# A change to a kernel

A Trainium2 kernel in raw Bass. Each change is traced through the code before it is run; then its result is given, and at the end why.

## The inputs

The reference program's inputs, by name, type and shape:

~~~text
x: float32 [2, 64, 1024]
ctx_4096: float32 [2, 1024, 1024]
L0_xattn_x1_scale: float32 [1]
L0_xattn_x1_zp: float32 [1]
L0_xattn_x2_scale: float32 [1]
L0_xattn_x2_zp: float32 [1]
L0_attn_Wq: float32 [1024, 1024]
L0_attn_Wk: float32 [256, 1024]
L0_attn_Wv: float32 [256, 1024]
L0_attn_Wo: float32 [1024, 1024]
L0_ffn_qweight: int8 [1024, 1024]
L0_ffn_scales: float32 [1024]
L0_ffn_bias: float32 [1024]
L0_ffn_lora_A: float32 [16, 1024]
L0_ffn_lora_B: float32 [1024, 16]
~~~

## The kernel

This version passes the check below.

~~~python
from contextlib import ExitStack
import concourse.bass as bass
from concourse import mybir
P = 128
B, T, E = 2, 64, 1024
KT = E // P
HALF = 512
HKV, DH = 8, 32
A, R = 2, 4
G = 4
LORA_R = 16
LORA_SCALE = 2.0
EPS = 1e-5
QSHIFT = 128.0
UNITS = B * KT
LOADS = [(u, 2) for u in range(0, UNITS - 2, 2)] + [(UNITS - 2, 1), (UNITS - 1, 1)]
V_EARLY = 5
WARM_1, WARM_3, WARM_4 = 10, 4, 10
F32 = mybir.dt.float32
BF16 = mybir.dt.bfloat16
U8 = mybir.dt.uint8
I8 = mybir.dt.int8
ALU = mybir.AluOpType
ACT = mybir.ActivationFunctionType
AX = mybir.AxisListType
def unit(u):
    return (u // 2) % B, (u // 4) * 2 + u % 2
C_ID, C_COS, C_SIN, C_MASK = 0, P, P + DH, P + 2 * DH
C_ALL = P + 2 * DH + T
S1, S2, Z1, Z2 = range(4)
def build(nc, x, ctx_in, params, consts, wkvT, wqT, woT, qwT, aT, bT, bias, scales, out):
    with ExitStack() as es:
        def sb(name, shape, dt):
            return es.enter_context(nc.sbuf_tensor(name, shape, dt))
        def sem(name):
            return es.enter_context(nc.semaphore(name))
        bank = [es.enter_context(nc.psum_tensor(f"bank{i}", [P, HALF], F32)) for i in range(8)]
        raw = sb("raw", [P, UNITS * E], F32)
        ctx_u8 = sb("ctx_u8", [P, UNITS, E], U8)
        ctxq = sb("ctxq", [P, UNITS * E], BF16)
        wq = sb("wq", [P, KT, E], F32)
        wkv = sb("wkv", [P, KT, HALF], F32)
        cst = sb("cst", [P, C_ALL], F32)
        par = sb("par", [P, 4], F32)
        sc = sb("sc", [P, 8], F32)
        xs = sb("xs", [P, E], F32)
        x0r = sb("x0r", [P, E], F32)
        x1 = sb("x1", [P, E], F32)
        x2 = sb("x2", [P, E], F32)
        nrm = sb("nrm", [P, E], F32)
        nT = sb("nT", [P, KT, P], F32)
        y_u8 = sb("y_u8", [P, E], U8)
        q1 = sb("q1", [P, E], BF16)
        q1T = sb("q1T", [P, KT, P], BF16)
        onesb = sb("onesb", [P, T], BF16)
        identb = sb("identb", [P, P], BF16)
        maskb = sb("maskb", [P, G * A, T], BF16)
        stats = sb("stats", [P, 2, 6], F32)
        mv = sb("mv", [P, 2], F32)
        halfsum = sb("halfsum", [P, 3, 2], F32)
        mean = sb("mean", [P, 3], F32)
        sqsum = sb("sqsum", [P, 3], F32)
        rs = sb("rs", [P, 3, 5], F32)
        rot_tab = sb("rot_tab", [P, 2 * DH], F32)
        rowsum = sb("rowsum", [P, 2], F32)
        warm = sb("warm", [P, 1], F32)
        kr = sb("kr", [P, A * R * DH], F32)
        v_tok = sb("v_tok", [P, A * R * DH], F32)
        v2 = sb("v2", [P, B, R * DH], F32)
        kT = sb("kT", [P, A, P], F32)
        rmax = sb("rmax", [P, R, 8], F32)
        rsum = sb("rsum", [P, R, 8], F32)
        rinv = sb("rinv", [P, R, 8], F32)
        cU = x0r[:, :].rearrange("p (a t) -> p a t", a=A)
        rinvX = sb("rinvX", [P, A, HALF], F32)
        lora = sb("lora", [3 * LORA_R, P], F32)
        bT3 = sb("bT3", [3 * LORA_R, E], F32)
        aTs = sb("aTs", [P, KT, LORA_R], F32)
        aTr = sb("aTr", [P, KT, LORA_R], F32)
        aT3 = sb("aT3", [P, KT, 3 * LORA_R], BF16)
        wo = raw[:, 0:8 * E].rearrange("p (k n) -> p k n", k=KT)
        late = raw[:, 8 * E:16 * E]
        qw_words = late[:, 0:2 * E].bitcast(mybir.dt.int32).rearrange("p (k n) -> p k n", k=KT)
        qw8 = late[:, 0:2 * E].bitcast(I8).rearrange("p (k n) -> p k n", k=KT)
        qwb = late[:, 2 * E:6 * E].bitcast(BF16).rearrange("p (k n) -> p k n", k=KT)
        scl = late[:, 6 * E:7 * E]
        bia = late[:, 7 * E:8 * E]
        att = ctxq[:, :].bitcast(F32)
        sS = att[:, 0:2048].rearrange("p (r c t) -> p r c t", r=R, c=8)
        eS = att[:, 2048:4096].rearrange("p (r c t) -> p r c t", r=R, c=8)
        pT = att[:, 4096:6144].rearrange("p (r i t) -> p r i t", r=R, i=G)
        qr = att[:, 6144:7168]
        rot = att[:, 7168:8192]
        tail = ctx_u8[:, :, :].rearrange("p u n -> p (u n)")
        qT = tail[:, 0:4 * E].bitcast(F32).rearrange("p (k t) -> p k t", k=KT)
        cT = tail[:, 4 * E:8 * E].bitcast(F32).rearrange("p (k t) -> p k t", k=KT)
        n_hi, n_mid, n_lo = (tail[:, (8 + 2 * j) * E:(10 + 2 * j) * E].bitcast(BF16)
                             .rearrange("p (k t) -> p k t", k=KT) for j in range(3))
        n_res = qT
        outs = sS[:, 0:2].rearrange("p r c t -> p (r c t)")
        sq_out = rot
        ident = cst[:, C_ID:C_ID + P]
        cos, sin = rot_tab[:, 0:DH], rot_tab[:, DH:2 * DH]
        XT = [bank[0], bank[1]]
        XP, XS = [bank[2], bank[3]], [bank[4], bank[5]]
        QP, KP, VP = [bank[7], bank[6]], bank[5], bank[4]
        KTP, QTP = bank[3], [bank[0], bank[1]]
        SCO = [bank[7], bank[6], bank[2], bank[5]]
        PTP = [bank[0], bank[1], bank[3], bank[4]]
        CTP, RIP = [bank[7], bank[6]], [bank[0], bank[1]]
        WOP = [bank[2], bank[5]]
        FFP = [bank[3], bank[4]]
        LDP = bank[7]
        LUP = [bank[6], bank[2]]
        s_par, s_cst, s_x = sem("par_loaded"), sem("cst_loaded"), sem("x_loaded")
        s_ctx = [sem(f"ctx{c}_loaded") for c in range(len(LOADS))]
        s_wq = [sem(f"wq{c}_loaded") for c in range(4)]
        s_wkv = [sem(f"wkv{c}_loaded") for c in range(2)]
        s_wo = [sem(f"wo{c}_loaded") for c in range(4)]
        s_qw, s_scl, s_bia = sem("qw_loaded"), sem("scales_loaded"), sem("bias_loaded")
        s_aT, s_bT = sem("aT_loaded"), sem("bT_loaded")
        s_vdup, s_out = sem("v2_ready"), sem("out_stored")
        s_warm = sem("warm_ready")
        s_sc = sem("scalars_step")
        s_cb = sem("bf16_constants_ready")
        s_ones = sem("ones_ready")
        s_bn = sem("bn_stats_done")
        s_mv = sem("mean_var_ready")
        s_var = sem("variance_ready")
        s_sd = sem("deviation_ready")
        s_nw = sem("newton_step")
        s_n0 = sem("x_normed")
        s_y = sem("q1_rounded")
        s_q1 = sem("q1_ready")
        s_row = sem("rowconst_ready")
        s_x0r = sem("x0r_ready")
        s_q1t = sem("q1_transposed")
        s_q1T = sem("q1T_ready")
        s_u8 = sem("ctx_rounded")
        s_cq = sem("ctxq_ready")
        s_cqv = sem("ctxq_last_half_ready")
        s_xs = sem("column_sums_done")
        s_xp = sem("cross_product_done")
        s_x1a = sem("x1_partial")
        s_x1 = sem("x1_ready")
        s_mean = sem("mean_ready")
        s_cen = sem("centred")
        s_nt = sem("norm_transposed")
        s_nTa = sem("nT_first_half_ready")
        s_nTb = sem("nT_second_half_ready")
        s_sq = sem("squares_summed")
        s_tab = sem("rotation_tables_ready")
        s_q = sem("q_done")
        s_k = sem("k_done")
        s_v = sem("v_done")
        s_vt = sem("v_tok_ready")
        s_rp = sem("rotation_products")
        s_rk = sem("rotated")
        s_qt = sem("q_transposed")
        s_qT = sem("qT_ready")
        s_kt = sem("k_transposed")
        s_kT = sem("kT_ready")
        s_s = sem("scores_done")
        s_max = sem("rowmax_ready")
        s_sub = sem("scores_shifted")
        s_exp = sem("exp_ready")
        s_pt = sem("exp_transposed")
        s_pT = sem("pT_ready")
        s_c = sem("attention_done")
        s_sum = sem("rowsum_ready")
        s_inv = sem("rinv_ready")
        s_rX = sem("rinvX_ready")
        s_rt = sem("rinv_transposed")
        s_cU = sem("cU_ready")
        s_cT = sem("cT_ready")
        s_o = sem("wo_done")
        s_x2 = sem("x2_ready")
        s_x2b = sem("x2_plus_bias")
        s_qwb = sem("qwb_ready")
        s_a3 = sem("aT_split_step")
        s_hi, s_res, s_mid, s_lo = (sem(n) for n in ("n_hi_ready", "n_res_ready", "n_mid_ready", "n_lo_ready"))
        s_ld, s_ldc, s_lu = sem("lora_down_done"), sem("lora_ready"), sem("lora_up_done")
        s_xl, s_ff, s_t, s_fin = sem("x2_plus_product"), sem("ffn_done"), sem("scaled_ready"), sem("final_ready")
        block = es.enter_context(nc.Block())
        def halves():
            return [(h, slice(h * HALF, (h + 1) * HALF)) for h in range(2)]
        @block.sync
        def _(sp):
            sp.dma_start(xs[:, :], x).then_inc(s_x, 16)
            for c, (u0, n) in enumerate(LOADS):
                b, k = unit(u0)
                src = ctx_in[b].rearrange("(k p) n -> p k n", p=P)[:, k:k + n, :]
                dst = raw[:, u0 * E:(u0 + n) * E].rearrange("p (k n) -> p k n", k=n)
                sp.dma_start(dst, src).then_inc(s_ctx[c], 16)
            wq_v = wqT.rearrange("(k p) n -> p k n", p=P)
            for c in range(4):
                h, kk = divmod(c, 2)
                ks, ns = slice(4 * kk, 4 * kk + 4), slice(h * HALF, (h + 1) * HALF)
                sp.dma_start(wq[:, ks, ns], wq_v[:, ks, ns]).then_inc(s_wq[c], 16)
            wkv_v = wkvT.rearrange("(k p) n -> p k n", p=P)
            for c in range(2):
                sp.dma_start(wkv[:, 4 * c:4 * c + 4, :], wkv_v[:, 4 * c:4 * c + 4, :]).then_inc(s_wkv[c], 16)
            sp.dma_start(aTs[:, :, :], aT.rearrange("p (k n) -> p k n", k=KT)).then_inc(s_aT, 16)
            wo_v = woT.rearrange("(k p) n -> p k n", p=P)
            sp.wait_ge(s_u8, UNITS + 1)
            for c in range(4):
                sp.dma_start(wo[:, 2 * c:2 * c + 2, :], wo_v[:, 2 * c:2 * c + 2, :]).then_inc(s_wo[c], 16)
            sp.dma_start(qw_words, qwT.rearrange("(k p) n -> p k n", p=P)).then_inc(s_qw, 16)
            sp.dma_start(bia, bias.partition_broadcast(P)).then_inc(s_bia, 16)
            for j in range(3):
                sp.dma_start(bT3[j * LORA_R:(j + 1) * LORA_R, :], bT).then_inc(s_bT, 16)
            sp.dma_start(scl, scales.partition_broadcast(P)).then_inc(s_scl, 16)
            sp.wait_ge(s_vt, 1)
            for b in range(B):
                for a in range(A):
                    sp.dma_start(v2[a * T:(a + 1) * T, b, :],
                                 v_tok[b * T:(b + 1) * T, a * P:(a + 1) * P]).then_inc(s_vdup, 16)
            for h, cols in halves():
                sp.wait_ge(s_fin, h + 1)
                sp.dma_start(out[:, cols], outs[:, cols]).then_inc(s_out, 16)
            sp.wait_ge(s_out, 32)
        @block.scalar
        def _(act):
            act.dma_start(par[:, :], params).then_inc(s_par, 16)
            act.dma_start(cst[:, :], consts).then_inc(s_cst, 16)
            def deviation(i):
                act.wait_ge(s_var, i + 1)
                nc.scalar.activation(rs[:, i, 1:2], rs[:, i, 0:1], ACT.Sqrt).then_inc(s_sd, 1)
            def squares(i):
                act.wait_ge(s_cen, 2 * i)
                nc.scalar.activation(sq_out, nrm[:, :], ACT.Square, accum_out=sqsum[:, i:i + 1]).then_inc(s_sq, 1)
            def widen(u):
                act.wait_ge(s_u8, u + 1)
                nc.scalar.activation(ctxq[:, u * E:(u + 1) * E], ctx_u8[:, u, :], ACT.Copy,
                                     bias=-QSHIFT).then_inc(s_cq, 1)
            act.wait_ge(s_warm, 1)
            nc.scalar.activation(warm[:, :], warm[:, :], ACT.Sqrt).then_inc(s_warm, 1)
            deviation(0)
            act.wait_ge(s_y, 1)
            nc.scalar.activation(q1[:, :], y_u8[:, :], ACT.Copy, bias=-QSHIFT,
                                 accum_out=rowsum[:, 0:1]).then_inc(s_q1, 1)
            widen(0)
            act.wait_ge(s_q1t, 1)
            nc.scalar.activation(q1T[:, :, :], XT[0][:, :].bitcast(BF16), ACT.Copy).then_inc(s_q1T, 1)
            for u in range(1, UNITS - 1):
                widen(u)
            u = UNITS - 1
            act.wait_ge(s_u8, u + 1)
            nc.scalar.activation(ctxq[:, u * E:u * E + HALF], ctx_u8[:, u, 0:HALF], ACT.Copy,
                                 bias=-QSHIFT).then_inc(s_cq, 1)
            act.wait_ge(s_nt, 1)
            nc.scalar.activation(nT[:, 0:4, :], XT[0][:, :], ACT.Copy).then_inc(s_nTa, 1)
            squares(1)
            deviation(1)
            nc.scalar.activation(warm[:, :], warm[:, :], ACT.Exp).then_inc(s_warm, 1)
            for h in range(2):
                act.wait_ge(s_qt, h + 1)
                nc.scalar.activation(qT[:, 4 * h:4 * h + 4, :], QTP[h][:, :], ACT.Copy).then_inc(s_qT, 1)
            act.wait_ge(s_kt, 1)
            nc.scalar.activation(kT[:, :, :], KTP[:, 0:2 * P], ACT.Copy).then_inc(s_kT, 1)
            def take_values():
                act.wait_ge(s_v, 1)
                act.wait_ge(s_nw, 8)
                nc.scalar.activation(v_tok[:, :], VP[:, 0:2 * P], ACT.Copy, scale=rs[:, 1, 4:5]).then_inc(s_vt, 1)
            def take_pT(r):
                act.wait_ge(s_pt, r + 1)
                nc.scalar.activation(pT[:, r], PTP[r][:, :], ACT.Copy).then_inc(s_pT, 1)
            for r in range(R):
                act.wait_ge(s_sub, r + 1)
                nc.scalar.activation(eS[:, r], sS[:, r], ACT.Exp, scale=float(DH) ** -0.5).then_inc(s_exp, 1)
                if r == 0:
                    take_values()
                if r >= 1:
                    take_pT(r - 1)
            take_pT(R - 1)
            for a in range(A):
                act.wait_ge(s_c, a + 1)
                nc.scalar.activation(cU[:, a, :], CTP[a][:, :], ACT.Copy).then_inc(s_cU, 1)
            nc.scalar.activation(warm[:, :], warm[:, :], ACT.Sqrt).then_inc(s_warm, 1)
            act.wait_ge(s_qw, 16)
            for k in range(KT):
                nc.scalar.activation(qwb[:, k, :], qw8[:, k, :], ACT.Copy).then_inc(s_qwb, 1)
            for h in range(2):
                ks = slice(4 * h, 4 * h + 4)
                act.wait_ge(s_nt, 2 + h + 1)
                nc.scalar.activation(n_hi[:, ks, :], XT[h][:, :], ACT.Copy).then_inc(s_hi, 1)
            for h in range(2):
                ks = slice(4 * h, 4 * h + 4)
                act.wait_ge(s_res, h + 1)
                nc.scalar.activation(n_mid[:, ks, :], n_res[:, ks, :], ACT.Copy).then_inc(s_mid, 1)
            squares(2)
            deviation(2)
            act.wait_ge(s_ld, 1)
            nc.scalar.activation(lora[:, :], LDP[0:3 * LORA_R, 0:P], ACT.Copy, scale=LORA_SCALE).then_inc(s_ldc, 1)
        @block.gpsimd
        def _(pool):
            nc.gpsimd.memset(onesb[:, :], 1.0).then_inc(s_ones, 1)
            pool.wait_ge(s_row, 1)
            nc.gpsimd.tensor_scalar(x0r[:, :], xs[:, :], rowsum[:, 1:2], 0.0, ALU.add, ALU.add).then_inc(s_x0r, 1)
        @block.vector
        def _(dve):
            nc.vector.memset(warm[:, :], 1.0).then_inc(s_warm, 1)
            dve.wait_ge(s_par, 16)
            nc.vector.reciprocal(sc[:, 0:2], par[:, S1:S2 + 1])
            nc.vector.tensor_tensor(sc[:, 2:3], par[:, S1:S1 + 1], par[:, S2:S2 + 1], ALU.mult)
            nc.vector.tensor_scalar(sc[:, 3:5], par[:, Z1:Z2 + 1], -QSHIFT, None, ALU.add).then_inc(s_sc, 1)
            dve.wait_ge(s_sc, 1)
            nc.vector.tensor_scalar(sc[:, 5:7], sc[:, 3:5], sc[:, 2:3], -1.0, ALU.mult, ALU.mult).then_inc(s_sc, 1)
            dve.wait_ge(s_sc, 2)
            nc.vector.tensor_scalar(sc[:, 7:8], sc[:, 6:7], sc[:, 3:4], -float(E), ALU.mult, ALU.mult).then_inc(s_sc, 1)
            def newton(i):
                dve.wait_ge(s_sd, i + 1)
                nc.vector.reciprocal(rs[:, i, 2:3], rs[:, i, 1:2]).then_inc(s_nw, 1)
                dve.wait_ge(s_nw, 4 * i + 1)
                nc.vector.scalar_tensor_tensor(out=rs[:, i, 3:4], in0=rs[:, i, 2:3], scalar=rs[:, i, 0:1],
                                               in1=rs[:, i, 2:3], op0=ALU.mult, op1=ALU.mult).then_inc(s_nw, 1)
                dve.wait_ge(s_nw, 4 * i + 2)
                nc.vector.tensor_scalar(rs[:, i, 3:4], rs[:, i, 3:4], -0.5, 1.5, ALU.mult, ALU.add).then_inc(s_nw, 1)
                dve.wait_ge(s_nw, 4 * i + 3)
                nc.vector.tensor_tensor(rs[:, i, 4:5], rs[:, i, 3:4], rs[:, i, 2:3], ALU.mult).then_inc(s_nw, 1)
                dve.wait_ge(s_nw, 4 * i + 4)
            def centre(i, src):
                dve.wait_ge(s_x1 if i == 1 else s_x2, 2)
                nc.vector.tensor_scalar(mean[:, i:i + 1], halfsum[:, i, 0:1], halfsum[:, i, 1:2], -1.0 / E,
                                        ALU.add, ALU.mult).then_inc(s_mean, 1)
                dve.wait_ge(s_mean, i)
                for _, cols in halves():
                    nc.vector.tensor_scalar(nrm[:, cols], src[:, cols], mean[:, i:i + 1], None,
                                            ALU.add).then_inc(s_cen, 1)
            def variance(i):
                dve.wait_ge(s_sq, i)
                nc.vector.tensor_scalar(rs[:, i, 0:1], sqsum[:, i:i + 1], 1.0 / E, EPS,
                                        ALU.mult, ALU.add).then_inc(s_var, 1)
            dve.wait_ge(s_x, 16)
            for h, cols in halves():
                nc.vector.bn_stats(stats[:, h, :], xs[:, cols]).then_inc(s_bn, 1)
            dve.wait_ge(s_bn, 2)
            nc.vector.bn_aggr(mv[:, :], stats[:, :, :].rearrange("p a b -> p (a b)")).then_inc(s_mv, 1)
            dve.wait_ge(s_mv, 1)
            nc.vector.tensor_scalar(rs[:, 0, 0:1], mv[:, 1:2], EPS, None, ALU.add).then_inc(s_var, 1)
            newton(0)
            nc.vector.tensor_scalar(nrm[:, :], xs[:, :], mv[:, 0:1], rs[:, 0, 4:5],
                                    ALU.subtract, ALU.mult).then_inc(s_n0, 1)
            dve.wait_ge(s_sc, 3)
            dve.wait_ge(s_n0, 1)
            nc.vector.tensor_scalar(y_u8[:, :], nrm[:, :], sc[:, 0:1], par[:, Z1:Z1 + 1],
                                    ALU.mult, ALU.add).then_inc(s_y, 1)
            dve.wait_ge(s_cst, 16)
            nc.vector.tensor_copy(identb[:, :], ident)
            nc.vector.tensor_copy(maskb[:, :, :], cst[:, C_MASK:C_MASK + T].unsqueeze(1).to_broadcast([P, 8, T]))\
                .then_inc(s_cb, 1)
            def quantise(u, cols):
                src = raw[:, u * E:(u + 1) * E]
                nc.vector.tensor_scalar(ctx_u8[:, u, cols], src[:, cols], sc[:, 1:2], par[:, Z2:Z2 + 1],
                                        ALU.mult, ALU.add).then_inc(s_u8, 1)
            for c, (u0, n) in enumerate(LOADS):
                dve.wait_ge(s_ctx[c], 16)
                if c == 1:
                    dve.wait_ge(s_q1, 1)
                    nc.vector.tensor_scalar(rowsum[:, 1:2], rowsum[:, 0:1], sc[:, 6:7], sc[:, 7:8],
                                            ALU.mult, ALU.add).then_inc(s_row, 1)
                for u in range(u0, u0 + n):
                    if u < UNITS - 1:
                        quantise(u, slice(0, E))
            for _, cols in halves():
                quantise(UNITS - 1, cols)
            dve.wait_ge(s_u8, UNITS + 1)
            nc.vector.tensor_scalar(ctxq[:, UNITS * E - HALF:UNITS * E], ctx_u8[:, UNITS - 1, HALF:E], -QSHIFT, None,
                                    ALU.add).then_inc(s_cqv, 1)
            dve.wait_ge(s_x0r, 1)
            for h, cols in halves():
                dve.wait_ge(s_xs, h + 1)
                nc.vector.scalar_tensor_tensor(out=x1[:, cols], in0=XS[h][:, :], scalar=sc[:, 5:6],
                                               in1=x0r[:, cols], op0=ALU.mult, op1=ALU.add).then_inc(s_x1a, 1)
            for h, cols in halves():
                dve.wait_ge(s_x1a, h + 1)
                dve.wait_ge(s_xp, h + 1)
                nc.vector.scalar_tensor_tensor(out=x1[:, cols], in0=XP[h][:, :], scalar=sc[:, 2:3],
                                               in1=x1[:, cols], op0=ALU.mult, op1=ALU.add,
                                               accum_out=halfsum[:, 1, h:h + 1]).then_inc(s_x1, 1)
            centre(1, x1)
            dve.wait_ge(s_nt, 2)
            nc.vector.tensor_copy(nT[:, 4:8, :], XT[1][:, :].rearrange("p (k t) -> p k t", k=4)).then_inc(s_nTb, 1)
            variance(1)
            newton(1)
            nc.vector.tensor_scalar(rot_tab[:, :], cst[:, C_COS:C_COS + 2 * DH], rs[:, 1, 4:5], None,
                                    ALU.mult).then_inc(s_tab, 1)
            def rotate(n, src, dst, tmp, heads):
                s4 = src.rearrange("p (h d) -> p h d", d=DH)
                d3 = dst.rearrange("p (h d) -> p h d", d=DH)
                t3 = tmp.rearrange("p (h d) -> p h d", d=DH)
                hd = DH // 2
                nc.vector.tensor_tensor(d3, s4, cos.unsqueeze(1).to_broadcast([P, heads, DH]), ALU.mult)
                nc.vector.tensor_tensor(t3[:, :, 0:hd], s4[:, :, hd:DH],
                                        sin[:, 0:hd].unsqueeze(1).to_broadcast([P, heads, hd]), ALU.mult)
                nc.vector.tensor_tensor(t3[:, :, hd:DH], s4[:, :, 0:hd],
                                        sin[:, hd:DH].unsqueeze(1).to_broadcast([P, heads, hd]),
                                        ALU.mult).then_inc(s_rp, 1)
                dve.wait_ge(s_rp, n + 1)
                nc.vector.tensor_tensor(dst, dst, tmp, ALU.add).then_inc(s_rk, 1)
            dve.wait_ge(s_tab, 1)
            for h, cols in halves():
                dve.wait_ge(s_q, h + 1)
                rotate(h, QP[h][:, :], qr[:, cols], rot[:, cols], 16)
            dve.wait_ge(s_k, 1)
            rotate(2, KP[:, 0:2 * P], kr[:, :], rot[:, 0:2 * P], 8)
            dve.wait_ge(s_aT, 16)
            nc.vector.tensor_copy(aT3[:, :, 0:LORA_R], aTs[:, :, :]).then_inc(s_a3, 1)
            dve.wait_ge(s_a3, 1)
            nc.vector.tensor_tensor(aTr[:, :, :], aTs[:, :, :], aT3[:, :, 0:LORA_R], ALU.subtract).then_inc(s_a3, 1)
            dve.wait_ge(s_a3, 2)
            nc.vector.tensor_copy(aT3[:, :, LORA_R:2 * LORA_R], aTr[:, :, :]).then_inc(s_a3, 1)
            dve.wait_ge(s_a3, 3)
            nc.vector.tensor_tensor(aT3[:, :, 2 * LORA_R:3 * LORA_R], aTr[:, :, :], aT3[:, :, LORA_R:2 * LORA_R],
                                    ALU.subtract).then_inc(s_a3, 1)
            def shift(r):
                dve.wait_ge(s_s, r // 2 + 1)
                s3 = SCO[r][:, :].rearrange("p (c t) -> p c t", t=T)
                nc.vector.tensor_reduce(rmax[:, r, :], s3, AX.X, ALU.max).then_inc(s_max, 1)
                dve.wait_ge(s_max, r + 1)
                nc.vector.tensor_tensor(sS[:, r], s3, rmax[:, r, :].unsqueeze(2).to_broadcast([P, 8, T]),
                                        ALU.subtract).then_inc(s_sub, 1)
            def row_sums(r):
                dve.wait_ge(s_exp, r + 1)
                nc.vector.tensor_reduce(rsum[:, r, :], eS[:, r], AX.X, ALU.add).then_inc(s_sum, 1)
            shift(0)
            shift(1)
            row_sums(0)
            shift(2)
            row_sums(1)
            shift(3)
            row_sums(2)
            row_sums(3)
            dve.wait_ge(s_sum, R)
            nc.vector.reciprocal(rinv[:, :, :], rsum[:, :, :]).then_inc(s_inv, 1)
            dve.wait_ge(s_inv, 1)
            by_head = rinv[:, :, :].rearrange("p r (i a) -> p a i r", a=A)
            for a in range(A):
                nc.vector.tensor_copy(rinvX[:, a, :].rearrange("p (i r d) -> p i r d", i=G, d=DH),
                                      by_head[:, a].unsqueeze(3).to_broadcast([P, G, R, DH])).then_inc(s_rX, 1)
            for a in range(A):
                dve.wait_ge(s_cU, a + 1)
                dve.wait_ge(s_rt, a + 1)
                nc.vector.tensor_tensor(cT[:, 4 * a:4 * a + 4, :], RIP[a][:, :].rearrange("p (i t) -> p i t", i=G),
                                        cU[:, a, :].rearrange("p (i t) -> p i t", i=G), ALU.mult).then_inc(s_cT, 1)
            for h, cols in halves():
                dve.wait_ge(s_o, h + 1)
                nc.vector.scalar_tensor_tensor(out=x2[:, cols], in0=WOP[h][:, :], scalar=1.0, in1=x1[:, cols],
                                               op0=ALU.mult, op1=ALU.add,
                                               accum_out=halfsum[:, 2, h:h + 1]).then_inc(s_x2, 1)
            centre(2, x2)
            for h in range(2):
                ks = slice(4 * h, 4 * h + 4)
                dve.wait_ge(s_hi, h + 1)
                nc.vector.tensor_tensor(n_res[:, ks, :], XT[h][:, :].rearrange("p (k t) -> p k t", k=4),
                                        n_hi[:, ks, :], ALU.subtract).then_inc(s_res, 1)
            for h in range(2):
                ks = slice(4 * h, 4 * h + 4)
                dve.wait_ge(s_mid, h + 1)
                nc.vector.tensor_tensor(n_lo[:, ks, :], n_res[:, ks, :], n_mid[:, ks, :],
                                        ALU.subtract).then_inc(s_lo, 1)
            dve.wait_ge(s_bia, 16)
            nc.vector.tensor_tensor(x2[:, :], x2[:, :], bia, ALU.add).then_inc(s_x2b, 1)
            variance(2)
            newton(2)
            dve.wait_ge(s_x2b, 1)
            dve.wait_ge(s_scl, 16)
            for h, cols in halves():
                dve.wait_ge(s_ff, h + 1)
                nc.vector.scalar_tensor_tensor(out=outs[:, cols], in0=FFP[h][:, :], scalar=rs[:, 2, 4:5],
                                               in1=scl[:, cols], op0=ALU.mult, op1=ALU.mult).then_inc(s_t, 1)
                dve.wait_ge(s_t, h + 1)
                nc.vector.tensor_tensor(x2[:, cols], outs[:, cols], x2[:, cols], ALU.add).then_inc(s_xl, 1)
            for h, cols in halves():
                dve.wait_ge(s_lu, h + 1)
                dve.wait_ge(s_xl, h + 1)
                nc.vector.scalar_tensor_tensor(out=outs[:, cols], in0=LUP[h][:, :], scalar=rs[:, 2, 4:5],
                                               in1=x2[:, cols], op0=ALU.mult, op1=ALU.add).then_inc(s_fin, 1)
        @block.tensor
        def _(pe):
            def keep_warm(n, spare):
                for _ in range(n):
                    nc.tensor.matmul(spare[:, 0:HALF], identb[:, :], maskb[:, :, :].rearrange("p c t -> p (c t)"),
                                     start=True, stop=True)
            pe.wait_ge(s_cb, 1)
            pe.wait_ge(s_q1, 1)
            q1p = XT[0][:, :].bitcast(BF16)
            for k in range(KT):
                last = nc.tensor.transpose(q1p[:, k * P:(k + 1) * P], q1[:, k * P:(k + 1) * P], identb[:, :])
            last.then_inc(s_q1t, 1)
            pe.wait_ge(s_q1T, 1)
            pe.wait_ge(s_ones, 1)
            for u in range(UNITS):
                b, k = unit(u)
                toks = slice(b * T, (b + 1) * T)
                pe.wait_ge(s_cq, u + 1)
                for dst, lhsT, done in ((XS, onesb[:, :], s_xs), (XP, q1T[:, k, toks], s_xp)):
                    for h, _ in halves():
                        if u == UNITS - 1 and h == 1:
                            pe.wait_ge(s_cqv, 1)
                        last = nc.tensor.matmul(dst[h][toks, :], lhsT, ctxq[:, u * E + h * HALF:u * E + (h + 1) * HALF],
                                                start=(k == 0), stop=(k == KT - 1))
                        if u == UNITS - 1:
                            last.then_inc(done, 1)
            pe.wait_ge(s_cst, 16)
            keep_warm(WARM_1, bank[6])
            def transpose_centred(i):
                for h in range(2):
                    pe.wait_ge(s_cen, 2 * (i - 1) + h + 1)
                    for j in range(4):
                        k = 4 * h + j
                        last = nc.tensor.transpose(XT[h][:, j * P:(j + 1) * P], nrm[:, k * P:(k + 1) * P], ident)
                    last.then_inc(s_nt, 1)
            def project(dst, weight, k0, k1):
                for k in range(k0, k1):
                    last = nc.tensor.matmul(dst, nT[:, k, :], weight(k), start=(k == 0), stop=(k == KT - 1))
                return last
            transpose_centred(1)
            pe.wait_ge(s_nTa, 1)
            for h, cols in halves():
                pe.wait_ge(s_wq[2 * h], 16)
                project(QP[h][:, :], lambda k: wq[:, k, cols], 0, 4)
                if h == 0:
                    pe.wait_ge(s_nTb, 1)
                pe.wait_ge(s_wq[2 * h + 1], 16)
                project(QP[h][:, :], lambda k: wq[:, k, cols], 4, KT).then_inc(s_q, 1)
            def transpose_queries(h):
                pe.wait_ge(s_rk, h + 1)
                for j in range(4):
                    last = nc.tensor.transpose(QTP[h][:, j * P:(j + 1) * P],
                                               qr[:, (4 * h + j) * P:(4 * h + j + 1) * P], ident)
                last.then_inc(s_qt, 1)
            def open_scores(r):
                nc.tensor.matmul(SCO[r][:, :], identb[:, :], maskb[:, :, :].rearrange("p c t -> p (c t)"),
                                 start=True, stop=False, skip_group_check=True)
            transpose_queries(0)
            pe.wait_ge(s_wkv[0], 16)
            project(KP[:, 0:2 * P], lambda k: wkv[:, k, 0:2 * P], 0, 4)
            pe.wait_ge(s_wkv[1], 16)
            project(KP[:, 0:2 * P], lambda k: wkv[:, k, 0:2 * P], 4, KT).then_inc(s_k, 1)
            transpose_queries(1)
            for r in range(3):
                open_scores(r)
            project(VP[:, 0:2 * P], lambda k: wkv[:, k, 2 * P:4 * P], 0, V_EARLY)
            pe.wait_ge(s_rk, 3)
            for a in range(A):
                last = nc.tensor.transpose(KTP[:, a * P:(a + 1) * P], kr[:, a * P:(a + 1) * P], ident)
            last.then_inc(s_kt, 1)
            open_scores(3)
            pe.wait_ge(s_qT, 2)
            pe.wait_ge(s_kT, 1)
            for pair in range(2):
                for a in range(A):
                    for i in range(G):
                        c = 2 * i + a
                        for b in range(B):
                            for r in range(2 * pair, 2 * pair + 2):
                                rows, toks = slice(r * DH, (r + 1) * DH), slice(b * T, (b + 1) * T)
                                last = nc.tensor.matmul(SCO[r][toks, c * T:(c + 1) * T], qT[rows, 4 * a + i, toks],
                                                        kT[rows, a, toks], start=False, stop=True,
                                                        skip_group_check=True)
                last.then_inc(s_s, 1)
                if pair == 0:
                    project(VP[:, 0:2 * P], lambda k: wkv[:, k, 2 * P:4 * P], V_EARLY, KT).then_inc(s_v, 1)
            def transpose_exp(r):
                pe.wait_ge(s_exp, r + 1)
                if r == R - 1:
                    pe.wait_ge(s_vt, 1)
                e2 = eS[:, r].rearrange("p (i a) t -> p i (a t)", a=A)
                for i in range(G):
                    last = nc.tensor.transpose(PTP[r][:, i * P:(i + 1) * P], e2[:, i, :], ident)
                last.then_inc(s_pt, 1)
            def attend(r):
                pe.wait_ge(s_pT, r + 1)
                for b in range(B):
                    for a in range(A):
                        rows = slice(a * T, (a + 1) * T)
                        dst = CTP[a][r * DH:(r + 1) * DH, :].rearrange("p (i t) -> p i t", i=G)
                        last = nc.tensor.matmul(dst[:, :, b * T:(b + 1) * T], v2[rows, b, r * DH:(r + 1) * DH],
                                                pT[rows, r, :, b * T:(b + 1) * T],
                                                start=(b == 0), stop=True, skip_group_check=True)
                        if r == R - 1 and b == B - 1:
                            last.then_inc(s_c, 1)
            transpose_exp(0)
            transpose_exp(1)
            pe.wait_ge(s_vdup, 16 * A * B)
            pe.wait_ge(s_sub, 2)
            attend(0)
            transpose_exp(2)
            attend(1)
            transpose_exp(3)
            attend(2)
            attend(3)
            for a in range(A):
                pe.wait_ge(s_rX, a + 1)
                for i in range(G):
                    last = nc.tensor.transpose(RIP[a][:, i * P:(i + 1) * P], rinvX[:, a, i * P:(i + 1) * P], ident)
                last.then_inc(s_rt, 1)
            keep_warm(WARM_3, WOP[0])
            for h, cols in halves():
                for k in range(KT):
                    if h == 0 and k % 4 == 0:
                        pe.wait_ge(s_cT, k // 4 + 1)
                    if h == 0 and k % 2 == 0:
                        pe.wait_ge(s_wo[k // 2], 16)
                    last = nc.tensor.matmul(WOP[h][:, :], cT[:, k, :], wo[:, k, cols],
                                            start=(k == 0), stop=(k == KT - 1))
                last.then_inc(s_o, 1)
            keep_warm(WARM_4, bank[6])
            transpose_centred(2)
            def part(n, src, ready, h):
                for k in range(KT):
                    if h == 0 and k % 4 == 0:
                        pe.wait_ge(ready, k // 4 + 1)
                    last = nc.tensor.matmul(FFP[h][:, :], src[:, k, :], qwb[:, k, h * HALF:(h + 1) * HALF],
                                            start=(n == 0 and k == 0), stop=(n == 2 and k == KT - 1),
                                            skip_group_check=True)
                if n == 2:
                    last.then_inc(s_ff, 1)
            def lora_down(n, src):
                for k in range(KT):
                    last = nc.tensor.matmul(LDP[0:3 * LORA_R, 0:P], aT3[:, k, :], src[:, k, :],
                                            start=(n == 0 and k == 0), stop=(n == 2 and k == KT - 1))
                if n == 2:
                    last.then_inc(s_ld, 1)
            pe.wait_ge(s_qwb, KT)
            pe.wait_ge(s_a3, 4)
            part(0, n_hi, s_hi, 0)
            part(0, n_hi, s_hi, 1)
            lora_down(0, n_hi)
            part(1, n_mid, s_mid, 0)
            part(1, n_mid, s_mid, 1)
            lora_down(1, n_mid)
            pe.wait_ge(s_lo, 2)
            lora_down(2, n_lo)
            part(2, n_lo, s_lo, 0)
            part(2, n_lo, s_lo, 1)
            pe.wait_ge(s_bT, 48)
            pe.wait_ge(s_ldc, 1)
            for h, cols in halves():
                nc.tensor.matmul(LUP[h][:, :], lora[:, :], bT3[:, cols], start=True, stop=True).then_inc(s_lu, 1)
def _rope_tables(np):
    f = np.float32
    inv = (f(1.0) / f(500000.0) ** (np.arange(0, DH, 2, dtype=f) / f(DH))).astype(f)
    wavelen = f(2.0 * np.pi) / inv
    ctx_len, hi, lo, factor = 2048, 4.0, 1.0, 32.0
    cut_lo, cut_hi = ctx_len / hi, ctx_len / lo
    base = np.where(wavelen > cut_hi, inv / f(factor), inv).astype(f)
    smooth = (f(ctx_len) / wavelen - f(lo)) / f(hi - lo)
    smoothed = (f(1.0) - smooth) * base / f(factor) + smooth * base
    medium = ~(wavelen < cut_hi) & ~(wavelen > cut_lo)
    inv = np.where(medium, smoothed, base).astype(f)
    ang = np.arange(T, dtype=f)[:, None] * inv[None, :]
    c, s = np.cos(ang).astype(f), np.sin(ang).astype(f)
    return np.concatenate([c, c], 1), np.concatenate([-s, s], 1)
def kernel(**inputs):
    import numpy as _np
    import concourse.bacc as _bacc
    from concourse import mybir as _mybir
    from concourse.bass_utils import run_bass_kernel_spmd as _run
    f = _np.float32
    cos, sin = _rope_tables(_np)
    mask = _np.where(_np.tril(_np.ones((T, T), bool)), f(0), f(-1e30)).astype(f)
    consts = _np.concatenate([_np.eye(P, dtype=f)] + [_np.tile(t, (B, 1)) for t in (cos, sin, mask)], 1)
    def rows(n):
        return _np.asarray(inputs[n])
    params = _np.stack([_np.broadcast_to(rows("L0_xattn_" + n).reshape(1), (P,))
                        for n in ("x1_scale", "x2_scale", "x1_zp", "x2_zp")], 1)
    perm = _np.arange(E).reshape(A, R, G, DH).transpose(0, 2, 1, 3).reshape(-1)
    arrays = {
        "x": rows("x").reshape(P, E),
        "ctx": rows("ctx_4096"),
        "params": params,
        "consts": consts,
        "wkvT": _np.concatenate([rows("L0_attn_Wk"), rows("L0_attn_Wv")], 0).T,
        "wqT": rows("L0_attn_Wq")[perm].T,
        "woT": rows("L0_attn_Wo").T[perm],
        "qwT": _np.ascontiguousarray(rows("L0_ffn_qweight").T).view(_np.int32),
        "aT": rows("L0_ffn_lora_A").T.reshape(KT, P, LORA_R).transpose(1, 0, 2).reshape(P, KT * LORA_R),
        "bT": rows("L0_ffn_lora_B").T,
        "bias": rows("L0_ffn_bias").reshape(E),
        "scales": rows("L0_ffn_scales").reshape(E),
    }
    arrays = {k + "_dram": _np.ascontiguousarray(v) for k, v in arrays.items()}
    nc = _bacc.Bacc("TRN2", target_bir_lowering=False, num_devices=1)
    args = [nc.dram_tensor(k, v.shape, _mybir.dt.from_np(v.dtype), kind="ExternalInput").ap()
            for k, v in arrays.items()]
    out = nc.dram_tensor("out_dram", (P, E), F32, kind="ExternalOutput").ap()
    build(nc, *args, out)
    r = _run(nc, [arrays], core_ids=[0])
    return r.results[0]["out_dram"].reshape(B, T, E)
~~~

## The check

Each version is built for the chip and then run in the instruction-level simulator with its race detector on. The run must end, and the outputs must be finite and agree with the reference within bounds. A version can fail by a data race, a semaphore race, a deadlock, NaN or inf, wrong values, a read of memory that it has not written, or a refusal by the build. The simulator fills memory that was never written with NaN and refuses most reads of bytes that still belong to an earlier tile.

## Change 1, to the kernel above

~~~diff
--- before.py
+++ after.py
@@ -25,8 +25,8 @@
 AX = mybir.AxisListType
 def unit(u):
     return (u // 2) % B, (u // 4) * 2 + u % 2
-C_ID, C_COS, C_SIN, C_MASK = 0, P, P + DH, P + 2 * DH
-C_ALL = P + 2 * DH + T
+C_ID, C_COS, C_SIN, C_MASK, C_SEL, C_BATCH = (sum((0, P, DH, DH, T, P)[:i + 1]) for i in range(6))
+C_ALL = C_BATCH + B
 S1, S2, Z1, Z2 = range(4)
 def build(nc, x, ctx_in, params, consts, wkvT, wqT, woT, qwT, aT, bT, bias, scales, out):
     with ExitStack() as es:
@@ -65,7 +65,8 @@
         rowsum = sb("rowsum", [P, 2], F32)
         warm = sb("warm", [P, 1], F32)
         kr = sb("kr", [P, A * R * DH], F32)
-        v_tok = sb("v_tok", [P, A * R * DH], F32)
+        rs_b = sb("rs_b", [P, B], F32)
+        rs_key = sb("rs_key", [P, B], F32)
         v2 = sb("v2", [P, B, R * DH], F32)
         kT = sb("kT", [P, A, P], F32)
         rmax = sb("rmax", [P, R, 8], F32)
@@ -104,7 +105,7 @@
         XT = [bank[0], bank[1]]
         XP, XS = [bank[2], bank[3]], [bank[4], bank[5]]
         QP, KP, VP = [bank[7], bank[6]], bank[5], bank[4]
-        KTP, QTP = bank[3], [bank[0], bank[1]]
+        KTP, QTP, RKP = bank[3], [bank[0], bank[1]], bank[3]
         SCO = [bank[7], bank[6], bank[2], bank[5]]
         PTP = [bank[0], bank[1], bank[3], bank[4]]
         CTP, RIP = [bank[7], bank[6]], [bank[0], bank[1]]
@@ -119,7 +120,8 @@
         s_wo = [sem(f"wo{c}_loaded") for c in range(4)]
         s_qw, s_scl, s_bia = sem("qw_loaded"), sem("scales_loaded"), sem("bias_loaded")
         s_aT, s_bT = sem("aT_loaded"), sem("bT_loaded")
-        s_vdup, s_out = sem("v2_ready"), sem("out_stored")
+        s_out = sem("out_stored")
+        s_v2 = sem("v2_ready")
         s_warm = sem("warm_ready")
         s_sc = sem("scalars_step")
         s_cb = sem("bf16_constants_ready")
@@ -153,7 +155,9 @@
         s_q = sem("q_done")
         s_k = sem("k_done")
         s_v = sem("v_done")
-        s_vt = sem("v_tok_ready")
+        s_rb = sem("rs_by_batch_ready")
+        s_rkp = sem("rs_by_key_done")
+        s_rk2 = sem("rs_by_key_ready")
         s_rp = sem("rotation_products")
         s_rk = sem("rotated")
         s_qt = sem("q_transposed")
@@ -210,11 +214,6 @@
             for j in range(3):
                 sp.dma_start(bT3[j * LORA_R:(j + 1) * LORA_R, :], bT).then_inc(s_bT, 16)
             sp.dma_start(scl, scales.partition_broadcast(P)).then_inc(s_scl, 16)
-            sp.wait_ge(s_vt, 1)
-            for b in range(B):
-                for a in range(A):
-                    sp.dma_start(v2[a * T:(a + 1) * T, b, :],
-                                 v_tok[b * T:(b + 1) * T, a * P:(a + 1) * P]).then_inc(s_vdup, 16)
             for h, cols in halves():
                 sp.wait_ge(s_fin, h + 1)
                 sp.dma_start(out[:, cols], outs[:, cols]).then_inc(s_out, 16)
@@ -256,12 +255,16 @@
             for h in range(2):
                 act.wait_ge(s_qt, h + 1)
                 nc.scalar.activation(qT[:, 4 * h:4 * h + 4, :], QTP[h][:, :], ACT.Copy).then_inc(s_qT, 1)
+            act.wait_ge(s_rkp, 1)
+            nc.scalar.activation(rs_key[:, :], RKP[:, 2 * P:2 * P + B], ACT.Copy).then_inc(s_rk2, 1)
             act.wait_ge(s_kt, 1)
             nc.scalar.activation(kT[:, :, :], KTP[:, 0:2 * P], ACT.Copy).then_inc(s_kT, 1)
             def take_values():
-                act.wait_ge(s_v, 1)
-                act.wait_ge(s_nw, 8)
-                nc.scalar.activation(v_tok[:, :], VP[:, 0:2 * P], ACT.Copy, scale=rs[:, 1, 4:5]).then_inc(s_vt, 1)
+                act.wait_ge(s_v, A)
+                act.wait_ge(s_rk2, 1)
+                for b in range(B):
+                    nc.scalar.activation(v2[:, b, :], VP[:, b * P:(b + 1) * P], ACT.Copy,
+                                         scale=rs_key[:, b:b + 1]).then_inc(s_v2, 1)
             def take_pT(r):
                 act.wait_ge(s_pt, r + 1)
                 nc.scalar.activation(pT[:, r], PTP[r][:, :], ACT.Copy).then_inc(s_pT, 1)
@@ -385,6 +388,8 @@
             newton(1)
             nc.vector.tensor_scalar(rot_tab[:, :], cst[:, C_COS:C_COS + 2 * DH], rs[:, 1, 4:5], None,
                                     ALU.mult).then_inc(s_tab, 1)
+            nc.vector.tensor_scalar(rs_b[:, :], cst[:, C_BATCH:C_BATCH + B], rs[:, 1, 4:5], None,
+                                    ALU.mult).then_inc(s_rb, 1)
             def rotate(n, src, dst, tmp, heads):
                 s4 = src.rearrange("p (h d) -> p h d", d=DH)
                 d3 = dst.rearrange("p (h d) -> p h d", d=DH)
@@ -515,6 +520,17 @@
                 for k in range(k0, k1):
                     last = nc.tensor.matmul(dst, nT[:, k, :], weight(k), start=(k == 0), stop=(k == KT - 1))
                 return last
+            def values(k0, k1):
+                for k in range(k0, k1):
+                    for b in range(B):
+                        for a in range(A):
+                            last = nc.tensor.matmul(VP[a * T:(a + 1) * T, b * P:(b + 1) * P],
+                                                    nT[:, k, b * T:(b + 1) * T],
+                                                    wkv[:, k, (2 + a) * P:(3 + a) * P],
+                                                    start=(k == 0 and b == 0), stop=(k == KT - 1),
+                                                    skip_group_check=True)
+                            if k == KT - 1 and b == B - 1:
+                                last.then_inc(s_v, 1)
             transpose_centred(1)
             pe.wait_ge(s_nTa, 1)
             for h, cols in halves():
@@ -541,7 +557,10 @@
             transpose_queries(1)
             for r in range(3):
                 open_scores(r)
-            project(VP[:, 0:2 * P], lambda k: wkv[:, k, 2 * P:4 * P], 0, V_EARLY)
+            pe.wait_ge(s_rb, 1)
+            nc.tensor.matmul(RKP[:, 2 * P:2 * P + B], cst[:, C_SEL:C_SEL + P], rs_b[:, :], start=True,
+                             stop=True).then_inc(s_rkp, 1)
+            values(0, V_EARLY)
             pe.wait_ge(s_rk, 3)
             for a in range(A):
                 last = nc.tensor.transpose(KTP[:, a * P:(a + 1) * P], kr[:, a * P:(a + 1) * P], ident)
@@ -561,11 +580,11 @@
                                                         skip_group_check=True)
                 last.then_inc(s_s, 1)
                 if pair == 0:
-                    project(VP[:, 0:2 * P], lambda k: wkv[:, k, 2 * P:4 * P], V_EARLY, KT).then_inc(s_v, 1)
+                    values(V_EARLY, KT)
             def transpose_exp(r):
                 pe.wait_ge(s_exp, r + 1)
                 if r == R - 1:
-                    pe.wait_ge(s_vt, 1)
+                    pe.wait_ge(s_v2, B)
                 e2 = eS[:, r].rearrange("p (i a) t -> p i (a t)", a=A)
                 for i in range(G):
                     last = nc.tensor.transpose(PTP[r][:, i * P:(i + 1) * P], e2[:, i, :], ident)
@@ -583,7 +602,7 @@
                             last.then_inc(s_c, 1)
             transpose_exp(0)
             transpose_exp(1)
-            pe.wait_ge(s_vdup, 16 * A * B)
+            pe.wait_ge(s_v2, B)
             pe.wait_ge(s_sub, 2)
             attend(0)
             transpose_exp(2)
@@ -661,7 +680,8 @@
     f = _np.float32
     cos, sin = _rope_tables(_np)
     mask = _np.where(_np.tril(_np.ones((T, T), bool)), f(0), f(-1e30)).astype(f)
-    consts = _np.concatenate([_np.eye(P, dtype=f)] + [_np.tile(t, (B, 1)) for t in (cos, sin, mask)], 1)
+    consts = _np.concatenate([_np.eye(P, dtype=f)] + [_np.tile(t, (B, 1)) for t in (cos, sin, mask)]
+                             + [_np.tile(_np.eye(T, dtype=f), (B, A)), _np.repeat(_np.eye(B, dtype=f), T, 0)], 1)
     def rows(n):
         return _np.asarray(inputs[n])
     params = _np.stack([_np.broadcast_to(rows("L0_xattn_" + n).reshape(1), (P,))
~~~

### Trace

1. Hunks in order.
- Constants: `C_SEL`, `C_BATCH` and a wider `C_ALL`.
- SBUF: `v_tok` goes, `rs_b` and `rs_key` `[P, 2]` come.
- PSUM: `RKP = bank[3]`, shared with `KTP`.
- Semaphores: `s_vdup` and `s_vt` go; `s_v2`, `s_rb`, `s_rkp`, `s_rk2` come.
- Sync: four `v2` DMAs and their `s_vt` wait go.
- Scalar: a copy of `RKP[:, 256:258]` to `rs_key` comes before the `kT` copy. `take_values` writes `v2` in two copies.
- Vector: `rs_b` is written after `rot_tab`.
- Tensor: `values` replaces the V projection, the `RKP` matmul precedes it, and waits move to `s_v2`.
- Host: two blocks are appended to `consts`.

2. Constants. The prefix sums are 0, 128, 160, 192, 256, 384, so `C_ALL` is 386. The host widths are 128+32+32+64+128+2 = 386. `rot_tab` still reads columns 128:192 and the mask 192:256. The new columns arrive by the same DMA under `s_cst`. Vector and Tensor both wait for 16 there before their first use. This agrees.

3. Is the reordered scale right? `rs_b[p, b]` is rs[p] when p // 64 == b, else 0. The selector is 1 where k % 64 == m % 64. Thus out[m, b] = rs[64b + m % 64]. For m = 70, b = 1 that is rs[70], the factor of token 6 in batch 1. Row 70 of `v2` is a = 1, t = 6, so the factor matches.

4. Do the values land where `attend` reads them? `VP[a*64:(a+1)*64, b*128:(b+1)*128]` takes `nT[:, k, b*64:(b+1)*64]` against `wkv` columns (2+a)*128 onward. Row a*64+t, block b holds V of token b*64+t, head group a. The removed DMAs copied `v_tok[b*T.., a*P..]` to `v2[a*T.., b]`, the same map. Weight offsets are 256 and 384, ending at 512. Every stationary is 64 columns wide, with outputs starting at partition 0 or 64, both legal column positions.

5. Can the start flags lose a partial sum? At k = 0 the order is (b0,a0) start, (b0,a1) start, (b1,a0) no start, (b1,a1) no start. The Trainium skill's PSUM page says a first matmul clears bits across the whole bank for the quadrants written. For a = 0 those are quadrants 0-1, for a = 1 quadrants 2-3, so neither clears the other. (b1,a0) finds cleared bits and overwrites columns 128:256. At k = 4 all four accumulate, and at k = 7 all four finish. `values(0, 5)` and `values(5, 8)` cover k once each. The score matmuls in between write banks 7 and 6. The sums survive.

6. Semaphore counts. `s_v` rises only at k = 7, b = 1, for a = 0 and a = 1: it reaches 2, and Scalar waits for `A` = 2. The b = 0 outputs were issued earlier, and the matmuls complete in order. `s_v2` reaches 2 and Tensor waits for `B` = 2. `s_rb`, `s_rkp` and `s_rk2` each reach 1. No `s_vdup` or `s_vt` wait remains.

7. Could the queues lock? Vector writes `rs_b` before `rotate(0)`, after `newton(1)` ends with its own wait at 8. Tensor reaches the `s_rb` wait after both query transposes. Scalar has then only the two `qT` copies before `s_rkp`. Scalar's `take_values` follows exp 0 and waits for `values(5, 8)`, which needs nothing from `take_values`. Tensor's first `s_v2` wait precedes `attend(0)`. No cycle appears.

8. Scale operand and reuse of bank 4. `rs_key[:, b:b+1]` is `[P, 1]` in SBUF, and Scalar waits on `s_rk2` for its own earlier write. The dropped `s_nw` wait is covered, since `rs_b` follows it and feeds `s_rkp`. `PTP[3]` is bank 4: `transpose_exp(3)` waits for `s_v2` at 2, after both reads. Before `values`, Vector's `XS[0]` read is behind `s_cen`. Both sides of bank 4 close.

9. Bank 3 before the new matmul: `XP[1]` was read by Vector for `x1`, and `centre(1)` waited on `s_x1` before the `s_cen` that Tensor awaited. The matmul itself has a `[P, P]` FP32 stationary and a moving operand of 2 columns, start and stop both set. It writes all 128 partitions at columns 256:258. Its operands are written and waited for.

10. Bank 3 after it: what orders Scalar's read of `RKP[:, 2 * P:2 * P + B]` with Tensor's next writes to that bank? Tensor runs matmul, `s_rkp` to 1, `values(0, V_EARLY)` with 20 matmuls into bank 4, `pe.wait_ge(s_rk, 3)`, then two transposes into `KTP[:, 0:256]`, bank 3 on all quadrants. Scalar runs `act.wait_ge(s_rkp, 1)`, then its read. `s_rk` comes from Vector only.

11. Is there an indirect order through Vector? `rotate(2)` waits on `s_k`, `s_rp` and Tensor's earlier signals. Its predecessors wait on `s_q` and `s_tab`. Nothing from Scalar after `deviation(1)` enters this chain. Tensor's next waits on Scalar are `s_qT` at 2 and `s_kT` at 1, both after the `KTP` transposes. `s_rk2` is awaited only by Scalar itself. So the read and the transposes are unordered.

12. Do disjoint columns save it? Columns 0:256 and 256:258 share no byte, so data is not overwritten, and a transpose's start clears bits rather than data. The Trainium skill's PSUM page, however, states that a Tensor write and a Scalar read in one bank and quadrant collide even at disjoint columns, and that guarding must be by bank and quadrant. The 20 matmuls usually give Scalar ample time, but that is duration, not a dependency.

13. Is this a new kind of access? In the old code bank 3 was read by Scalar only after `s_kt`, and `PTP[2]` came behind `s_kT`. The `VP`, `SCO` and `CTP` reuses likewise have semaphores between readers and the next bank writer. The new read is the one left without one.

14. Weighing. Arithmetic, counts, flags and operands all close. The one open place is Scalar's `RKP` read in bank 3 beside Tensor's `KTP` transposes. A detector that judges by bank order should report it; one that looks only at overlapping bytes or actual overlap in time would let it through. The forecast is a PSUM bank conflict, with moderate confidence.

Verdict before the run: it fails with a data race (chance of passing: 35 in 100).

### Result

The version failed with a data race.

~~~text
PsumBankConflict: PSUM bank conflict (core 0): PE WRITE(bank3) and the earlier Activation READ(bank3) both use PSUM bank 3, partitions 0-31, and nothing orders them: the earlier instruction is Activation instruction #29 and engine PE is only synchronized with Activation instructions through #25.
Prior Instruction I-141 : ACT Activation wait:S[rs_by_key_done]>=1 out=[dt.float32@rs_key_set:[[2, 128], [1, 2]]] in=[dt.float32@bank3_set+256:[[512, 128], [1, 2]], 0, 1, 0] func=ActivationFunctionType.Copy  update:S[rs_by_key_ready]++1
Current Instruction I-585 :  PE Matmult wait:S[rotated]>=3 out=[dt.float32@bank3_set:[[512, 128], [1, 128]]] in=[dt.float32@cst_set:[[386, 128], [1, 128]], dt.float32@kr_set:[[256, 128], [1, 128]]] start_tensor_calc=True stop_tensor_calc=True is_transpose=True tile_size=(128, 128) tile_position=(0, 0) 
~~~

## Trying a fix

Step 10 found this. The prior Activation instruction #29 (I-141) is the `rs_key` copy from `bank3_set+256`; I-585 is the first `KTP` transpose, which waits only for `rotated` at 3. PE is synchronized with Activation only through #25, so the transposes must also wait for `s_rk2`.

~~~diff
--- before.py
+++ after.py
@@ -563,4 +563,5 @@
             values(0, V_EARLY)
             pe.wait_ge(s_rk, 3)
+            pe.wait_ge(s_rk2, 1)
             for a in range(A):
                 last = nc.tensor.transpose(KTP[:, a * P:(a + 1) * P], kr[:, a * P:(a + 1) * P], ident)
~~~

`s_rk2` rises when the copy completes, so both `KTP` transposes follow the bank 3 read. The copy needs only the two query transposes and the `RKP` matmul, all issued before the new wait, so no cycle forms. The count reaches 1 once and nothing lowers it. The `kT` copy still follows `s_kt`. What remains is a fault in the new `values` tiles or `v2` copies that this race hid; their flags and counts close on paper. Chance of passing: 90 in 100.

The patched version passed the check.

The run confirms that the added wait cures the fault: nothing else changed and the check passed, though the patched version was not run on a chip. It orders the two `KTP` transposes after the `rs_key` copy, and so also after the Scalar work before it, the two `qT` copies included. The forecast's "needs only the two query transposes and the `RKP` matmul" holds for Tensor's late signals; Scalar's order also puts the copy behind `s_var` and earlier waits. No other place needed mending to pass the check.

## Why change 1 failed

The deciding rule is in the message and in the Trainium skill's PSUM page: a Tensor write and a Scalar read of one bank and quadrant must be ordered, even at disjoint columns.

Before the change, Scalar read bank 3 in the `kT` copy and later in `take_pT(2)`; `s_kT` held Tensor's next write there after the first read, and `s_pT` after the second.

A run on a chip can go wrong if the two overlap: the page reports `PSUM_COLLISION` and mostly wrong data in the colliding reader.

The trace in hindsight. The verdict before the run was right, and by the right cause. Steps 10 and 11 decided it. The message's #25 fits step 11: counting the two DMAs and each activation, the 25th is `deviation(1)` and the 29th is the `rs_key` copy.

The figures 386 columns, 20 matmuls, `s_v` at 2 and `s_v2` at 2 all recount.

Step 14 left open whether the detector judges by bank order or by overlapping bytes; the result settles that it judges by bank. Step 12's "usually give Scalar ample time" is an estimate that no run measured. The patched version, which adds only the wait, supports in the simulator the closures of steps 2 to 9.

To carry over. When a small new result is placed in unused columns of a PSUM bank, check that the next Tensor write to any column of that bank, in a quadrant that is read, is ordered after the read, directly or through another engine. Matmuls issued in between are not an order.
